# A change to a kernel

A Trainium2 kernel in raw Bass. Each change is traced through the code before it is run; then its result is given, and at the end why.

## The inputs

From the reference program:

~~~python
kernel_name = 'mk_adaln_d1_jaxref_r8_ed8d82'
~~~

The reference program's inputs, by name, type and shape:

~~~text
L0_attn_x: float32 [1, 1024, 256]
L0_attn_Wq: float32 [256, 256]
L0_attn_bq: float32 [256]
L0_attn_Wk: float32 [256, 256]
L0_attn_bk: float32 [256]
L0_attn_Wv: float32 [256, 256]
L0_attn_bv: float32 [256]
L0_attn_Wo: float32 [256, 256]
L0_attn_bo: float32 [256]
L0_attn_slopes: float32 [16]
L0_ffn_router_w: float32 [16, 256]
L0_ffn_expert_bias: float32 [16]
L0_ffn_gate_proj: float32 [16, 256, 224]
L0_ffn_up_proj: float32 [16, 256, 224]
L0_ffn_down_proj: float32 [16, 224, 256]
L0_c: float32 [1, 256]
L0_wmod: float32 [256, 1536]
~~~

## The kernel

This version passes the check below. Parts that the changes do not touch are left out, as marked.

~~~python
from contextlib import ExitStack
import numpy as np
import concourse.bass as bass
from concourse import mybir
F32 = mybir.dt.float32
BF16 = mybir.dt.bfloat16
U32 = mybir.dt.uint32
I32 = mybir.dt.int32
ALU = mybir.AluOpType
ACT = mybir.ActivationFunctionType
AX_X = mybir.AxisListType.X
P = 128
T = 1024
NT = T // P
E = 256
KE = E // P
H = 16
D = E // H
G = 4
QG = T // G
H_LOOP = 14
N_SUM = H_LOOP * NT
CH = 512
NCH = T // CH
TC = CH // P
NU = NCH * NT
LN_EPS = 1e-5
GATE_MIN = 0.25
HT = P // D
Q_PARTS = (0, 1, 0, 1, 2, 0)
K_PARTS = (0, 0, 1, 1, 0, 2)
R_MX = 4 * D
R_QK = 6 * D
R_AL = 6 * TC
R_M = 2
R_ALL = R_QK + R_AL + R_M
W_DIST = T + (NT - 1) * P
DIST0 = (NT - 1) * P
SLOTS = 2
D_SLOTS = 4
H_ACT = 3
C_EXP = 7
N_PROJ = {(-2, 1): 2, (-2, 2): 2, (-2, 3): 2, (-1, 0): 2}
NX = 16
TOPK = 4
INTER = 224
IH = INTER // 2
WARM_LOAD = 14
WARM_GATHER = 10
NTAB = 48
OWN_DVE = (0, 2, 4, 6)
SUM_DVE = (0, 1, 3, 4, 6, 7)
SUM_POOL = (2, 5)
MAX_TILES = (T * TOPK + NX * (P - 1)) // P
def host_constants():
    def bf16_bits(a):
        return (np.ascontiguousarray(a, np.float32).view(np.uint32) >> 16).astype(np.uint16)
# ... lines 58 to 85 left out
def on_partitions(ap, n):
    return bass.AP(ap.tensor, ap.offset, [[0, n]] + [list(a) for a in ap.ap])
def adaln_block(nc, a, out):
    with ExitStack() as ctx:
        def sb(name, shape, dt=F32):
            return ctx.enter_context(nc.sbuf_tensor(name, shape, dt))
        def sem(name):
            return ctx.enter_context(nc.semaphore(name))
        def dram(name, shape, dt):
            return nc.dram_tensor(name, shape, dt, kind="Internal").ap()
# ... lines 96 to 98 left out
        os_rows = dram("os_rows", [H_LOOP, 2 * D, T], F32)
        inv_rows = dram("inv_rows", [H_LOOP, T], F32)
# ... lines 101 to 106 left out
        def carver(flat):
            used = [0]
            def carve(shape, dt=F32):
                n = int(np.prod(shape[1:])) * (1 if dt in (F32, U32, I32) else 2) // (1 if dt in (F32, U32, I32) else 4)
                v = flat[0:shape[0], used[0]:used[0] + n]
                used[0] += n
                assert used[0] <= flat.shape[1]
                v = v if dt == F32 else v.bitcast(dt)
                names = "abcdef"[:len(shape) - 1]
                return v.rearrange(f"p ({' '.join(names)}) -> p {' '.join(names)}",
                                   **{c: m for c, m in zip(names[1:], shape[2:])}) if len(shape) > 2 else v
            return carve
# ... lines 119 to 175 left out
        sum_c = sb("sum_c", [N_SUM, P])
        attT = sb("attT", [P, KE, T])
        inv = hT
# ... lines 179 to 192 left out
        before = late([P, NT, NX])
# ... lines 194 to 226 left out
        ps = ctx.enter_context(nc.psum_tensor("ps", [P, 8, CH], F32))
# ... lines 228 to 261 left out
        raw_mod = sem("raw_mod")
        qk_first = sem("qk_first")
        qk_rest = sem("qk_rest")
        qk_second = sem("qk_second")
        qk_split = sem("qk_split")
        qk_head = [sem(f"qk_head{h}") for h in range(2)]
        qk_stored = [sem(f"qk_stored{n}") for n in range(3)]
        qk_terms = sem("qk_terms")
        mx_in = [sem(f"mx_in{s}") for s in range(2)]
        al_done = sem("al_done")
        al_stored = sem("al_stored")
        v_done = sem("v_done")
        st_in = [sem(f"st_in{s}") for s in range(SLOTS)]
        al_ld = [sem(f"al_ld{s}") for s in range(SLOTS)]
# ... lines 276 to 291 left out
        o_stored = [sem("o_stored0"), sem("o_stored1")]
        sums_in = sem("sums_in")
        sums_done = sem("sums_done")
        inv_stored = sem("inv_stored")
        att_in = sem("att_in")
# ... lines 297 to 349 left out
        WQ, WK, MODA, XT, Q0, K0, WV, WO, MODB, GATE, V0, Q1, K1 = 0, 1, 2, 3, 7, 9, 11, 12, 13, 14, 15, 19, 21
        N_GROUPS = 23
        emptied_by = (["dve"] * 3 + ["act", "dve"] * 2 + ["act"] * 16)
        bank_of = [0, 1, 2, 3, 4, 5, 6, 7, 2, 3, 4, 5, 6, 2, 3, 4, 5, 6, 7, 4, 5, 6, 4]
        def count(group, engine):
            return sum(e == engine for e in emptied_by[:group + 1])
        def wait_emptied(eng, group):
            s = dve_evac if emptied_by[group] == "dve" else act_evac
            eng.wait_ge(s, count(group, emptied_by[group]))
        def settle(eng):
            eng.sem_inc(settled, 1)
        def at(i, c, k=1):
            return k * (4 * i + c)
        def steps(step):
            for c in range(-2, H):
                step(c)
        def maxima(c, p):
            g, q = (c + 1, 6) if p == 0 else (c + 2, 2 * p - 2)
            return (g, q) if 0 <= g < H else None
        def own_unit(j):
            return NCH * j + j // TC
        def tiles(eng, tile, first, last):
            for k in range(first, 8):
                tile(0, k)
            with eng.Fori(2, MAX_TILES // 4) as i:
                for c in range(4):
                    tile(i, c)
            for k in range(MAX_TILES // 4 * 4, last):
                tile(MAX_TILES // 4, k - MAX_TILES // 4 * 4)
        def store_term(eng, w, f, first, last, g):
            rows, part = ((q_rows, Q_PARTS[g]), (k_rows, K_PARTS[g]))[w]
            return eng.dma_start(rows[first:last, D * g:D * g + D, :],
                                 qk_part[D * first - P * f:D * last - P * f, w, f, part, :])
        @block.sync
        def _(sp):
# ... lines 385 to 389 left out
            def load_w(n):
                w = a[("Wq", "Wk", "Wv", "Wo")[n]]
                sp.dma_start(w_raw[:, n], w.rearrange("(k p) e -> p k e", p=P)).then_inc(w_in[n], 16)
# ... lines 393 to 399 left out
            sp.dma_start(rw_raw, a["router_w"]).then_inc(router_in, 16)
            sp.dma_start(q_st[R_QK:R_QK + R_AL], a["query_rows"].bitcast(BF16).unsqueeze(1).broadcast_to([R_AL, SLOTS, T])).then_inc(rows_in, 16)
            sp.dma_start(k_st[R_QK + R_AL:R_ALL].rearrange("p c s n -> p (c s) n"),
                         a["one_rows"].bitcast(BF16).unsqueeze(1).broadcast_to([R_M, NCH * SLOTS, T])).then_inc(rows_in, 16)
            def store_head(h, w):
                rows, p0 = (q_rows, k_rows)[w], D * h
                for k in range(2):
                    src = (qk_part[p0:p0 + D, 0, 0, 0:2, :] if w == 0 else
                           qk_part[p0:p0 + D, 1, 0, k:k + 1, :].broadcast_to([D, 2, T]))
                    sp.dma_start(rows[h, 2 * D * k:2 * D * k + 2 * D, :].rearrange("(g r) t -> r g t", g=2),
                                 src).then_inc(qk_head[h], 16)
            def store_terms(n, first, last, terms):
                for w in range(2):
                    for g in terms:
                        store_term(sp, w, 0, first, last, g).then_inc(qk_stored[n], 16)
            def load_max(g):
                for r in range(2):
                    sp.dma_start(qx[R_MX * r:R_MX * r + R_MX, g % 2, :], q_rows[g, 0:R_MX, :]).then_inc(mx_in[g % 2], 16)
                    sp.dma_start(kx[R_MX * r:R_MX * r + R_MX, g % 2, :],
                                 k_rows[g, 0:R_MX, CH * r:CH * r + CH]).then_inc(mx_in[g % 2], 16)
            def load_st(h):
                s = h % SLOTS
                sp.dma_start(q_st[0:R_QK, s, :], q_rows[h]).then_inc(st_in[s], 16)
                for ch in range(NCH):
                    sp.dma_start(k_st[0:R_QK, ch, s, :], k_rows[h]).then_inc(st_in[s], 16)
            def load_al(h):
                s = h % SLOTS
                for ch in range(NCH):
                    sp.dma_start(k_st[R_QK:R_QK + R_AL, ch, s, :],
                                 al_rows[:, h * NT + ch * TC:h * NT + ch * TC + TC, :]).then_inc(al_ld[s], 16)
# ... lines 430 to 439 left out
            sp.wait_ge(sign_done, 1)
            sp.dma_start(al_rows.rearrange("g r n -> r g n"), al_part[:]).then_inc(al_stored, 16)
            sp.wait_ge(qk_stored[0], 16 * 4)
            load_st(0)
            sp.wait_ge(al_stored, 16)
            load_al(0)
            load_st(1)
            load_al(1)
            def store_o(h):
                sp.wait_ge(o_evac, h + 1)
                sp.dma_start(os_rows[h].rearrange("r (g n) -> g r n", g=G), o_sb[:, h % 2, :]).then_inc(o_stored[h % 2], 16)
            def place_rows(g):
                sp.wait_ge(m_done, g + 1)
                for r in range(R_M):
                    to = R_QK + R_AL + r
                    sp.dma_start(q_st[to:to + 1, g % SLOTS, :].rearrange("p (i x) -> p i x", i=NT),
                                 m_row[:, r, :]).then_inc(m_in, 16)
            def step(c):
                if c == H - 2:
                    store_o(c - 1)
                if 2 <= c + 1 < H:
                    if c == 1:
                        sp.wait_ge(qk_stored[1], 16 * 4)
                    if c + 1 == HT:
                        sp.wait_ge(qk_stored[2], 16 * 12)
                    sp.wait_ge(st_ready, NU * c)
                    load_st(c + 1)
                    load_al(c + 1)
                if 0 <= c - 1 < H_LOOP - 1:
                    store_o(c - 1)
                if 0 <= c + 1 < H:
                    place_rows(c + 1)
                if 2 <= c + 3 < H:
                    if c == -1:
                        sp.wait_ge(qk_terms, 16 * 8)
                    if c + 3 == HT:
                        sp.wait_ge(qk_stored[2], 16 * 12)
                    sp.wait_ge(max_used, NT * c + 2 * NT)
                    load_max(c + 3)
                if c == -1:
                    sp.wait_ge(qk_split, 4)
                    store_terms(1, 2, HT, (4, 5))
            steps(step)
            for hf in range(NCH):
                sp.wait_ge(xn_done[hf], TC)
                sp.dma_start(xn_rows.rearrange("(t p) e -> p t e", p=P)[:, TC * hf:TC * hf + TC, :],
                             xn[:, TC * hf:TC * hf + TC, :]).then_inc(xn_stored, 16)
            for s in range(4):
# ... lines 488 to 498 left out
        def _(act):
            calls = [0]
            def call_table(func):
                calls[0] += 1
                act.activation(table_call[:, calls[0]:calls[0] + 1], table_call[:, 0:1], func)
# ... lines 504 to 518 left out
            def evac_qk(n, g, w, f, ch):
                act.wait_ge(pe_group, g + 1)
                if n >= 2:
                    act.wait_ge(qk_rest, n - 1)
                bias = q_bias_s[:, f:f + 1] if w == 0 else qk_bias[:, 1, f:f + 1]
                act.activation(qk_f[:, n % 2], ps[:, bank_of[g], :], ACT.Identity, bias=bias,
                               scale=D ** -0.5 if w == 0 else 1.0).then_inc(act_evac, 1)
                act.wait_ge(act_evac, count(g, "act"))
                act.copy(qk_part[:, w, f, 0, CH * ch:CH * ch + CH], qk_f[:, n % 2]).then_inc(qk_first, 1)
            def second_part(n, w, f, ch):
                act.wait_ge(qk_rest, n + 1)
                act.copy(qk_part[:, w, f, 1, CH * ch:CH * ch + CH], qk_r[:, n % 2]).then_inc(qk_second, 1)
            def make_bias_t(h):
                if h >= 2:
                    act.wait_ge(max_used, NT * h - NT)
                w = W_DIST // 3
                for third in range(3):
                    act.activation(bias_t[:, h % 2, w * third:w * third + w], dist[:, w * third:w * third + w], ACT.Identity,
                                   scale=slopes[:, h:h + 1]).then_inc(bias_a_done, 1)
# ... lines 538 to 551 left out
            act.copy(gates[:].rearrange("p g e -> p (g e)"), ps[:, bank_of[GATE], :]).then_inc(act_evac, 1)
            for g in range(4):
                act.wait_ge(pe_group, V0 + g + 1)
                act.copy(v_all[:, 2 * g:2 * g + 2, :].rearrange("p t e -> p (t e)"), ps[:, bank_of[V0 + g], :]).then_inc(act_evac, 1)
                act.wait_ge(qk_second, 4)
                for w in range(2):
                    store_term(act, w, 0, 2, HT, g).then_inc(qk_terms, 16)
            make_bias_t(1)
            call_table(ACT.Exp)
            for n in range(4, 8):
                evac_qk(n, Q1 + n - 4, (n - 4) // 2, 1, n % 2)
                if 4 < n < 7:
                    second_part(n - 1, (n - 5) // 2, 1, (n - 1) % 2)
            def part_rows(g):
                act.wait_ge(mT_ready, g + 1)
                if g >= 1:
                    act.wait_ge(m_done, g)
                act.copy(m_f[:], ps_m).then_inc(m_copied, 1)
            part_rows(0)
            second_part(6, 1, 1, 0)
            second_part(7, 1, 1, 1)
            def step(c):
                for u in range(NU):
                    j, ch = u // NCH, u % NCH
                    if c >= 0:
                        if j in OWN_DVE and u == own_unit(j):
                            act.wait_ge(own_done, len(OWN_DVE) * c + OWN_DVE.index(j) + 1)
                        else:
                            act.wait_ge(st_ready, NU * c + u + 1)
                        if ch == 0 and 4 * c + (j - 4) // 2 + 1 > 0:
                            act.wait_ge(pv_done, 4 * c + (j - 4) // 2 + 1)
                        act.activation(probs[:, j % 4, CH * ch:CH * ch + CH], ps_st[(NU * c + u) % 3],
                                       ACT.Exp).then_inc(exp_done, 1)
                    if u == 1 and c >= 1:
                        evac_o(c - 1)
                    if u == 3 and 1 <= c + 1 < H:
                        part_rows(c + 1)
                if c == -1:
                    make_bias_t(2)
            def evac_o(h):
                act.wait_ge(pv_done, 4 * h + 4)
                if h >= 2:
                    act.wait_ge(o_stored[h % 2], 16 * (h // 2))
                act.copy(o_sb[:, h % 2, :], ps_o).then_inc(o_evac, 1)
            steps(step)
            evac_o(H - 1)
            def root(hf):
                act.wait_ge(var2_done, hf + 1)
                act.activation(std[:, TC * hf:TC * hf + TC], std[:, TC * hf:TC * hf + TC], ACT.Sqrt).then_inc(std2_done, 1)
            call_table(ACT.Sqrt)
            act.wait_ge(turned, 1)
            act.copy(attT[P - 2 * D:P, 1, 0:CH], ps_turn[0]).then_inc(att_act, 1)
            root(0)
            act.wait_ge(rstd2_done, 1)
# ... lines 606 to 644 left out
        def _(pool):
# ... lines 646 to 658 left out
            def make_bias_p(h):
                pool.wait_ge(max_used, NT * h - NT)
                pool.tensor_scalar(bias_t[:, h % 2, :], dist[:], slopes[:, h:h + 1], None, ALU.mult).then_inc(bias_p_done, 1)
            def make_bias_d(h):
                if h >= D_SLOTS:
                    pool.wait_ge(exp_done, NU * (h - D_SLOTS + 1))
                pool.tensor_scalar(bias_d[:, h % D_SLOTS, :], dist[:, DIST0:DIST0 + P], slopes[:, h:h + 1], None,
                                   ALU.mult).then_inc(bias_d_done, 1)
            def stage_v(h):
                if h >= 2:
                    pool.wait_ge(pv_done, 4 * h - 4)
                pool.tensor_copy(v_st[:, h % 2, :, 0:D], v_all[:, :, D * h:D * h + D]).then_inc(v_staged, 1)
            chain = [0]
            def link(ins):
                chain[0] += 1
                ins.then_inc(pool_chain, 1)
                pool.wait_ge(pool_chain, chain[0])
# ... lines 676 to 679 left out
            link(pool.tensor_tensor(al_rest[:], al_key[:], al_part[:, 0, :], ALU.subtract))
            def third_part(n, w, f, ch):
                pool.wait_ge(qk_second, n + 1)
                pool.tensor_tensor(qk_part[:, w, f, 2, CH * ch:CH * ch + CH], qk_r[:, n % 2],
                                   qk_part[:, w, f, 1, CH * ch:CH * ch + CH], ALU.subtract).then_inc(qk_split, 1)
            def rest_of(n, w, f, ch):
                pool.wait_ge(qk_first, n + 1)
                pool.wait_ge(qk_split, n - 1)
                pool.tensor_tensor(qk_r[:, n % 2], qk_f[:, n % 2], qk_part[:, w, f, 0, CH * ch:CH * ch + CH],
                                   ALU.subtract).then_inc(qk_rest, 1)
# ... lines 690 to 701 left out
                                          v_bias[:].unsqueeze(1).broadcast_to([P, 2, E]), ALU.add)
                last.then_inc(v_done, 1)
            pool.wait_ge(v_init, 2)
            pool.wait_ge(v_done, 4)
            stage_v(0)
            stage_v(1)
            for n in range(4, 8):
                rest_of(n, (n - 4) // 2, 1, n % 2)
                if n > 4:
                    third_part(n - 1, (n - 5) // 2, 1, (n - 1) % 2)
            def split_rows(g):
                pool.wait_ge(m_copied, g + 1)
                if g >= 1:
                    pool.wait_ge(m_in, 16 * R_M * g)
                link(pool.tensor_copy(m_row[:, 0, :], m_f[:]))
                pool.tensor_tensor(m_row[:, 1, :], m_f[:], m_row[:, 0, :], ALU.subtract).then_inc(m_done, 1)
            split_rows(0)
            third_part(7, 1, 1, 1)
            pool.wait_ge(raw_mod, 1)
            pool.tensor_scalar(modc[:, 3, :], modc[:, 3, :], 1.0, None, ALU.add).then_inc(raw_mod, 1)
            def gate_signs():
                pool.wait_ge(act_evac, count(GATE, "act"))
                link(pool.tensor_scalar(gsign[:], gates[:], 0.0, 2.0, ALU.is_ge, ALU.mult))
                link(pool.tensor_scalar(gsign[:], gsign[:], -1.0, None, ALU.add))
            def gate_sizes():
                link(pool.tensor_tensor(gabs[:], gates[:], gsign[:], ALU.mult))
                link(pool.tensor_scalar(gabs[:], gabs[:], GATE_MIN, None, ALU.max))
            def gate_output():
                link(pool.tensor_tensor(gates[:], gabs[:], gsign[:], ALU.mult))
                pool.wait_ge(act_evac, count(WO, "act"))
                pool.tensor_tensor(wo_sb[:], wT[:, 3], gates[:, 0:1, :].broadcast_to([P, KE, E]), ALU.mult).then_inc(wo_done, 1)
            def add_o_bias():
                link(pool.tensor_tensor(o_bias[:], o_bias[:], gates[:, 0, :], ALU.mult))
                pool.wait_ge(xh_done, NT)
                pool.tensor_tensor(x_sb[:], x_sb[:], o_bias[:].unsqueeze(1).broadcast_to([P, NT, E]), ALU.add).then_inc(xg_done, 1)
            def load_expert(n):
                for half, name in enumerate(("gate_proj", "up_proj")):
                    pool.dma_start(w_gu[:, n:n + 1, :, INTER * half:INTER * half + INTER],
                                   a[name][n:n + 1].rearrange("x (k p) n -> p x k n", p=P)).then_inc(w_done, 16)
                pool.dma_start(w_dn[0:IH, n:n + 1, :, :],
                               a["down_proj"][n:n + 1].rearrange("x (k p) n -> p x k n", p=IH)).then_inc(w_done, 16)
            def join_heads():
                for s in range(2):
                    pool.wait_ge(o_stored[s], 16 * H_LOOP // 2)
                half = P // D
                pool.dma_start(sum_c[:], os_rows[:, D, :].rearrange("h (a n) -> h a n", n=P)).then_inc(sums_in, 16)
                pool.dma_start(attT[:, 0, :], os_rows[0:half, 0:D, :]).then_inc(att_in, 16)
                pool.dma_start(attT[0:D * (H_LOOP - half), 1, :], os_rows[half:H_LOOP, 0:D, :]).then_inc(att_in, 16)
                pool.wait_ge(sums_done, 1)
                pool.dma_start(inv_rows.rearrange("h (a n) -> (h a) n", n=P), sum_c[:]).then_inc(inv_stored, 16)
                pool.wait_ge(inv_stored, 16)
                for k, (first, last) in enumerate(((0, half), (half, H_LOOP))):
                    pool.dma_start(inv[0:(last - first) * D, k, :],
                                   inv_rows[first:last].unsqueeze(1).broadcast_to([last - first, D, T])).then_inc(att_in, 16)
            def step(c):
                if 1 <= c and c + 1 < H:
                    stage_v(c + 1)
                if 0 <= c and c + 3 < H:
                    make_bias_d(c + 3)
                if 1 <= c + 1 < H:
                    split_rows(c + 1)
                if 0 <= c and c + 3 < H:
                    make_bias_p(c + 3)
                if 0 <= c < 3:
                    pool.wait_ge(qk_split, 8)
                    for w in range(2):
                        for g in (2 * c, 2 * c + 1):
                            store_term(pool, w, 1, HT, H, g).then_inc(qk_stored[2], 16)
                if c == 3:
                    gate_signs()
                if c == 4:
                    gate_sizes()
                if c == 5:
                    gate_output()
                if c == 6:
                    add_o_bias()
                if c == C_EXP:
                    for h in range(2):
                        pool.wait_ge(qk_head[h], 16 * 4)
                    for n in range(3):
                        pool.wait_ge(qk_stored[n], 16 * (4, 4, 12)[n])
                    pool.wait_ge(qk_terms, 16 * 8)
                    pool.wait_ge(al_stored, 16)
                    pool.wait_ge(wo_done, 1)
                    pool.wait_ge(pe_group, N_GROUPS)
                if c == H - 2:
                    join_heads()
                for n in range(first_expert(c), first_expert(c + 1)):
                    load_expert(n)
            def first_expert(c):
                return max(0, min(c, H - 3) - C_EXP) + max(0, c - H + 3) * 3
            steps(step)
            load_expert(H - 1)
            pool.wait_ge(tab_done, 1)
            pool.wait_ge(xn_stored, 32)
            def gather(n):
                if n >= 4:
                    pool.wait_ge(xgT_ready, n - 3)
                pool.indirect_dma_start(xg[:, n % 4, :], None, xn_rows,
                                        bass.IndirectOffsetOnAxis(ap=tab_i[:, n, 0:1].bitcast(U32), axis=0),
                                        bounds_check=T - 1, oob_is_err=False).then_inc(gathered[n % 4], 16)
            def scatter(n):
                pool.wait_ge(y_evac, n + 1)
                pool.indirect_dma_start(z_rows, bass.IndirectOffsetOnAxis(ap=tab_i[:, n, 1:2].bitcast(U32), axis=0),
                                        y_sb[:, n % 4, :], None, bounds_check=TOPK * T - 1,
                                        oob_is_err=False).then_inc(scattered[n % 4], 16)
# ... lines 808 to 824 left out
        def _(dve):
# ... lines 826 to 828 left out
            def link(ins):
                chain[0] += 1
                ins.then_inc(dve_chain, 1)
                dve.wait_ge(dve_chain, chain[0])
# ... lines 833 to 855 left out
            dve.tensor_copy(al_part[:, 3:6, :].rearrange("p g (j n) -> p g j n", n=P),
                            sign_part[:].unsqueeze(3).broadcast_to([P, 3, NT, P])).then_inc(sign_done, 1)
            dve.wait_ge(pe_group, MODA + 1)
            dve.tensor_copy(modc[:, 0:2, :].rearrange("p m k -> p (m k)"), ps[:, bank_of[MODA], 0:2 * KE]).then_inc(dve_evac, 1)
# ... lines 860 to 862 left out
            for ch in range(NCH):
                g = XT + KE * ch + 1
                dve.wait_ge(pe_group, g + 1)
                dve.tensor_scalar(hT[:, 1, CH * ch:CH * ch + CH], ps[:, bank_of[g], :], modc[:, 1, 1:2], modc[:, 0, 1:2],
                                  ALU.mult, ALU.add).then_inc(dve_evac, 1)
            dve.tensor_copy(cond_bc[:], cond_silu[:].unsqueeze(2).broadcast_to([P, KE, P])).then_inc(bc_done, 1)
            dve.wait_ge(consts_in, 16 * 4)
            dve.tensor_scalar(q_bias_s[:], qk_bias[:, 0, :], D ** -0.5, None, ALU.mult).then_inc(q_bias_done, 1)
# ... lines 871 to 878 left out
                dve.tensor_copy(qk_part[:, w, 0, 1, CH * ch:CH * ch + CH], qk_r[:, n % 2]).then_inc(qk_second, 1)
            def step(c):
                for p in range(NT // 2):
                    both = maxima(c, p)
                    if both:
                        row_max(*both)
                    if c >= 0:
                        own_tile(c, 2 * p)
                    if both:
                        row_max(both[0], both[1] + 1)
                    if c == H - 2 and p == 3:
                        invert_sums()
                    if c == H - 1 and p == 2:
                        normalise_last(H - 2)
                    if c == H - 1 and p == 3:
                        dve.wait_ge(att_in, 16 * 4)
                        normalise(slice(0, P), 0)
                        normalise(slice(0, P - 2 * D), 1)
            def row_max(g, q):
                n = NT * g + q
                if q == 0:
                    if g < H_ACT:
                        dve.wait_ge(bias_a_done, 3 * g + 3)
                    else:
                        dve.wait_ge(bias_p_done, g - H_ACT + 1)
                dve.wait_ge(max_ready, n + 1)
                off = DIST0 - P * q
                dve.tensor_tensor_reduce(
                    junk[:, n % 2, :], ps_max[n % 2].rearrange("p b n -> p (b n)"), bias_t[:, g % 2, off:off + T], 1.0, -3.0e38,
                    ALU.add, ALU.max, mx[:, g % 2, q:q + 1]).then_inc(max_used, 1)
            def own_tile(c, j):
                u, t = own_unit(j), j % TC
                bank = ps_st[(NU * c + u) % 3]
                if j == OWN_DVE[0]:
                    dve.wait_ge(bias_d_done, c + 1)
                dve.wait_ge(st_ready, NU * c + u + 1)
                dve.tensor_tensor(bank[:, t * P:t * P + P], bank[:, t * P:t * P + P], bias_d[:, c % D_SLOTS, :],
                                  ALU.add).then_inc(own_done, 1)
            def invert_sums():
                dve.wait_ge(sums_in, 16)
                dve.reciprocal(sum_c[:], sum_c[:]).then_inc(sums_done, 1)
            def normalise_last(h):
                dve.wait_ge(ot_ready, h - H_LOOP + 1)
                link(dve.reciprocal(rsum[:], ps_ot[:, :, :, D]))
                n = D * (h - H_LOOP)
                dve.tensor_tensor(attn_l[:, :, :, n:n + D], ps_ot[:, :, :, 0:D],
                                  rsum[:].unsqueeze(3).broadcast_to([P, 2, G, D]), ALU.mult).then_inc(att_last, 1)
            def normalise(rows, k):
                dve.tensor_tensor(attT[rows, k, :], attT[rows, k, :], inv[rows, k, :], ALU.mult).then_inc(att_done, 1)
            steps(step)
            normalise_last(H - 1)
            dve.wait_ge(turned, 2)
            dve.tensor_copy(attT[P - 2 * D:P, 1, CH:T], ps_turn[1]).then_inc(att_dve, 1)
            dve.wait_ge(xg_done, 1)
            def residual(t):
                dve.wait_ge(y1_ready, t + 1)
                dve.tensor_tensor(x_sb[:, t, :], ps[:, y1_banks[t % 4], 0:E], x_sb[:, t, :], ALU.add).then_inc(x2_done, 1)
                dve.wait_ge(x2_done, t + 1)
                dve.bn_stats(stats[:, t, :], x_sb[:, t, :]).then_inc(stats_done, 1)
            def variance(hf):
                dve.wait_ge(stats_done, TC * hf + TC)
                for n in range(TC * hf, TC * hf + TC):
                    last = dve.bn_aggr(mv[:, n, :], stats[:, n, :])
                link(last)
                dve.tensor_scalar(std[:, TC * hf:TC * hf + TC], mv[:, TC * hf:TC * hf + TC, 1], LN_EPS, None,
                                  ALU.add).then_inc(var2_done, 1)
# ... lines 945 to 962 left out
            def consts(n):
                col[0] += n
                return route[:, col[0] - n:col[0]]
# ... lines 966 to 1062 left out
        def _(pe):
            def group(g):
                b = bank_of[g]
                if b in bank_of[:g]:
                    wait_emptied(pe, max(n for n in range(g) if bank_of[n] == b))
                return ps[:, b, :]
            def transpose_w(w, g):
                pe.wait_ge(w_in[w], 16)
                b = group(g)
                for k in range(KE):
                    for f in range(KE):
                        last = pe.transpose(b[:, k * E + f * P:k * E + f * P + P],
                                            w_raw[:, w, f, k * P:k * P + P], ident[:])
                last.then_inc(pe_group, 1)
            def modulations(b, first, n):
                for m in range(KE * n):
                    for k in range(KE):
                        o = (KE * first + m) * P
                        last = pe.matmul(b[:, m:m + 1], wmod[:, k, o:o + P], cond_silu[:, k:k + 1],
                                         start=(k == 0), stop=(k == KE - 1))
                return last
            def project_t(g, w, f, ch, k):
                b = group(g) if k == 0 else ps[:, bank_of[g], :]
                ins = pe.matmul(b, wT[:, w, k, f * P:f * P + P], hT[:, k, CH * ch:CH * ch + CH],
                                start=(k == 0), stop=(k == KE - 1))
                if k == KE - 1:
                    ins.then_inc(pe_group, 1)
# ... lines 1090 to 1115 left out
            def keep_warm(n, bank):
                for _ in range(n):
                    pe.matmul(ps[:, bank, :], junk[:, 0, 0:P], junk[:, 1, 0:CH], start=True, stop=True)
# ... lines 1119 to 1144 left out
            def project_rest(count):
                for s in range(projected[0], projected[0] + count):
                    n, k = s // KE, s % KE
                    project_t(Q1 + n, n // NCH, 1, n % NCH, k)
                projected[0] += count
            def step(c):
                if c == 0:
                    pe.wait_ge(act_evac, count(N_GROUPS - 1, "act"))
                    pe.wait_ge(rows_in, 16 * 2)
                    pe.wait_ge(late_in, 16 * 3)
                for p in range(NT // 2):
                    both = maxima(c, p)
                    if both:
                        scores(*both)
                        scores(both[0], both[1] + 1)
                    if p == 1 and 0 <= c + 1 < H:
                        rows_t(c + 1)
                    if c < 0:
                        project_rest(N_PROJ.get((c, p), 0))
                    if c >= 0:
                        scores_t(c, 2 * p, 0)
                        scores_t(c, 2 * p, 1)
                        scores_t(c, 2 * p + 1, 0)
                    if p == 0 and c >= 1:
                        sum_pv(c - 1, 3)
                    elif p >= 1 and c >= 0:
                        sum_pv(c, p - 1)
                    if c >= 0:
                        scores_t(c, 2 * p + 1, 1)
                    if c == H - 1 and p == 1:
                        merge_o(H - 2)
            def scores(g, q):
                n, s = NT * g + q, g % 2
                if n == 0:
# ... lines 1179 to 1188 left out
            def scores_t(c, j, ch):
                s, u = c % SLOTS, NCH * j + ch
                n = NU * c + u
                if u == 0:
                    pe.wait_ge(st_in[s], 48 * (c // SLOTS) + 48)
                    pe.wait_ge(m_in, 16 * R_M * (c + 1))
                    pe.wait_ge(al_ld[s], 32 * (c // SLOTS) + 32)
                    pe.wait_ge(bias_d_done, c + 1)
                if n >= 3:
                    pe.wait_ge(exp_done, n - 2)
                own = u == own_unit(j) and j not in OWN_DVE
                for g in range(G):
                    r = j * P + 32 * g
                    last = pe.matmul(ps_st[n % 3][32 * g:32 * g + 32, :], k_st[0:R_ALL, ch, s, r:r + 32],
                                     q_st[0:R_ALL, s, CH * ch:CH * ch + CH], start=True, stop=not own)
                if own:
                    t = j % TC
                    for g in range(G):
                        last = pe.matmul(ps_st[n % 3][32 * g:32 * g + 32, t * P:t * P + P], ident[:, 32 * g:32 * g + 32],
                                         bias_d[:, c % D_SLOTS, :], start=False, stop=True)
                last.then_inc(st_ready, 1)
            def sum_pv(c, pair):
                if pair == 0:
                    pe.wait_ge(v_staged, c + 1)
                    pe.wait_ge(m_copied, min(H, c + 2))
                    if c >= 1:
                        pe.wait_ge(o_evac, c)
                pe.wait_ge(exp_done, NU * c + 4 * pair + 4)
                for j in (2 * pair, 2 * pair + 1):
                    for g in range(G):
                        last = pe.matmul(ps_o[32 * g:32 * g + 32], v_st[:, c % 2, j, :], probs[:, j % 4, QG * g:QG * g + QG],
                                         start=(j == 0), stop=(j == NT - 1))
                last.then_inc(pv_done, 1)
            def rows_t(g):
                pe.wait_ge(max_used, NT * g + NT)
                if g == 0:
                    pe.wait_ge(act_evac, count(V0 + 3, "act"))
                elif g >= 2:
                    pe.wait_ge(o_evac, g - 1)
                pe.transpose(ps_m, mx[:, g % 2, :], ident[:]).then_inc(mT_ready, 1)
            def merge_o(h):
                pe.wait_ge(o_evac, h + 1)
                if h == H - 1:
                    pe.wait_ge(att_last, 1)
                for b in range(2):
                    last = pe.matmul(ps_ot[:, b].rearrange("p g d -> p (g d)"), o_sb[:, h % 2, P * b:P * b + P], pick,
                                     start=True, stop=True)
                last.then_inc(ot_ready, 1)
            def project_o(t, k):
                return pe.matmul(ps[:, y1_banks[t % 4], 0:E], attT[:, k, t * P:t * P + P], wo_sb[:, k, :],
                                 start=(k == 0), stop=(k == KE - 1))
            steps(step)
            sum_pv(H - 1, 3)
            pe.wait_ge(wo_done, 1)
            pe.wait_ge(att_done, 1)
            for t in range(3):
                project_o(t, 0)
            merge_o(H - 1)
            pe.wait_ge(att_last, 2)
            for t in range(NT):
                g, b = t // 2, t % 2
                last = pe.matmul(ps_turn[t // TC][:, t % TC * P:t % TC * P + P], attn_l[:, b, g, :], ident[:],
                                 start=True, stop=True)
                if t % TC == TC - 1:
# ... lines 1253 to 1296 left out
            def expert(i, c):
                return pe.value_load(exp_i[0:1, bass.ds(at(i, c), 1)], min_val=0, max_val=NX - 1)
# ... lines 1299 to 1340 left out
_INPUTS = {"x": "L0_attn_x", "Wq": "L0_attn_Wq", "Wk": "L0_attn_Wk", "Wv": "L0_attn_Wv", "Wo": "L0_attn_Wo",
# ... lines 1342 to 1345 left out
def kernel(**inputs):
# ... lines 1347 to 1352 left out
    aps = {n: nc.dram_tensor(f"in_{n}", v.shape, mybir.dt.from_np(v.dtype), kind="ExternalInput").ap()
           for n, v in arrays.items()}
    out = nc.dram_tensor("out_0", (T, E), F32, kind="ExternalOutput").ap()
# ... lines 1356 to 1359 left out
~~~

## The check

Each version is built for the chip and then run in the instruction-level simulator with its race detector on. The run must end, and the outputs must be finite and agree with the reference within bounds. A version can fail by a data race, a semaphore race, a deadlock, NaN or inf, wrong values, a read of memory that it has not written, or a refusal by the build. The simulator fills memory that was never written with NaN and refuses most reads of bytes that still belong to an earlier tile. The race detector takes semaphore waits and drains, with what follows from them, as order. Queue order serves between TensorE's matmuls and transposes, except in the row-tile case below; on another engine it does not order a compute instruction's write after an earlier compute instruction's read, whatever the distance. It also counts as data races, when nothing orders them, two engines on one PSUM bank and 32-partition quadrant, reads included; two matmuls from different row tiles of one tiling mode into one bank and quadrant; and two Pool instructions in which different Q7 cores both read or both write the same 16 partitions, the cores being counted from each operand's start partition. A wait on an engine's compute instruction covers its earlier compute instructions. Most reads of SBUF or PSUM bytes last written under another tensor's name are refused, padding included.

## Change 1, to the kernel above

~~~diff
--- before.py
+++ after.py
@@ -265,8 +265,8 @@
         qk_second = sem("qk_second")
         qk_split = sem("qk_split")
         qk_head = [sem(f"qk_head{h}") for h in range(2)]
-        qk_stored = [sem(f"qk_stored{n}") for n in range(3)]
-        qk_terms = sem("qk_terms")
+        qk_stored = [sem(f"qk_stored{n}") for n in range(4)]
+        qk_terms = [sem(f"qk_terms{n}") for n in range(3)]
         mx_in = [sem(f"mx_in{s}") for s in range(2)]
         al_done = sem("al_done")
         al_stored = sem("al_stored")
@@ -366,6 +366,8 @@
         def maxima(c, p):
             g, q = (c + 1, 6) if p == 0 else (c + 2, 2 * p - 2)
             return (g, q) if 0 <= g < H else None
+        def own_by_dve(c, j):
+            return j in OWN_DVE and (c < H - 1 or j < 4)
         def own_unit(j):
             return NCH * j + j // TC
         def tiles(eng, tile, first, last):
@@ -443,8 +445,6 @@
             load_st(0)
             sp.wait_ge(al_stored, 16)
             load_al(0)
-            load_st(1)
-            load_al(1)
             def store_o(h):
                 sp.wait_ge(o_evac, h + 1)
                 sp.dma_start(os_rows[h].rearrange("r (g n) -> g r n", g=G), o_sb[:, h % 2, :]).then_inc(o_stored[h % 2], 16)
@@ -454,14 +454,32 @@
                     to = R_QK + R_AL + r
                     sp.dma_start(q_st[to:to + 1, g % SLOTS, :].rearrange("p (i x) -> p i x", i=NT),
                                  m_row[:, r, :]).then_inc(m_in, 16)
+            def join_heads():
+                for s in range(2):
+                    sp.wait_ge(o_stored[s], 16 * H_LOOP // 2)
+                half = P // D
+                sp.dma_start(sum_c[:], os_rows[:, D, :].rearrange("h (a n) -> h a n", n=P)).then_inc(sums_in, 16)
+                sp.dma_start(attT[:, 0, :], os_rows[0:half, 0:D, :]).then_inc(att_in, 16)
+                sp.dma_start(attT[0:D * (H_LOOP - half), 1, :], os_rows[half:H_LOOP, 0:D, :]).then_inc(att_in, 16)
+            def join_inverses():
+                sp.wait_ge(sums_done, 1)
+                sp.dma_start(inv_rows.rearrange("h (a n) -> (h a) n", n=P), sum_c[:]).then_inc(inv_stored, 16)
+                sp.wait_ge(inv_stored, 16)
+                half = P // D
+                for k, (first, last) in enumerate(((0, half), (half, H_LOOP))):
+                    sp.dma_start(inv[0:(last - first) * D, k, :],
+                                 inv_rows[first:last].unsqueeze(1).broadcast_to([last - first, D, T])).then_inc(att_in, 16)
             def step(c):
                 if c == H - 2:
                     store_o(c - 1)
                 if 2 <= c + 1 < H:
                     if c == 1:
                         sp.wait_ge(qk_stored[1], 16 * 4)
+                    if c == 3:
+                        sp.wait_ge(qk_terms[1], 16 * 8)
+                        sp.wait_ge(qk_stored[3], 16 * 4)
                     if c + 1 == HT:
-                        sp.wait_ge(qk_stored[2], 16 * 12)
+                        sp.wait_ge(qk_stored[2], 16 * 4)
                     sp.wait_ge(st_ready, NU * c)
                     load_st(c + 1)
                     load_al(c + 1)
@@ -471,14 +489,22 @@
                     place_rows(c + 1)
                 if 2 <= c + 3 < H:
                     if c == -1:
-                        sp.wait_ge(qk_terms, 16 * 8)
+                        sp.wait_ge(qk_terms[0], 16 * 8)
+                    if c == 1:
+                        sp.wait_ge(qk_terms[1], 16 * 8)
                     if c + 3 == HT:
-                        sp.wait_ge(qk_stored[2], 16 * 12)
+                        sp.wait_ge(qk_terms[2], 16 * 8)
                     sp.wait_ge(max_used, NT * c + 2 * NT)
                     load_max(c + 3)
                 if c == -1:
+                    load_st(1)
+                    load_al(1)
                     sp.wait_ge(qk_split, 4)
-                    store_terms(1, 2, HT, (4, 5))
+                    store_terms(1, 2, 4, (4, 5))
+                if c == H - 2:
+                    join_heads()
+                if c == H - 1:
+                    join_inverses()
             steps(step)
             for hf in range(NCH):
                 sp.wait_ge(xn_done[hf], TC)
@@ -555,26 +581,26 @@
                 act.copy(v_all[:, 2 * g:2 * g + 2, :].rearrange("p t e -> p (t e)"), ps[:, bank_of[V0 + g], :]).then_inc(act_evac, 1)
                 act.wait_ge(qk_second, 4)
                 for w in range(2):
-                    store_term(act, w, 0, 2, HT, g).then_inc(qk_terms, 16)
+                    store_term(act, w, 0, 2, 4, g).then_inc(qk_terms[0], 16)
             make_bias_t(1)
             call_table(ACT.Exp)
-            for n in range(4, 8):
-                evac_qk(n, Q1 + n - 4, (n - 4) // 2, 1, n % 2)
-                if 4 < n < 7:
-                    second_part(n - 1, (n - 5) // 2, 1, (n - 1) % 2)
             def part_rows(g):
                 act.wait_ge(mT_ready, g + 1)
                 if g >= 1:
                     act.wait_ge(m_done, g)
                 act.copy(m_f[:], ps_m).then_inc(m_copied, 1)
-            part_rows(0)
-            second_part(6, 1, 1, 0)
+            for n in range(4, 8):
+                evac_qk(n, Q1 + n - 4, (n - 4) // 2, 1, n % 2)
+                if n == 6:
+                    part_rows(0)
+                if n > 4:
+                    second_part(n - 1, (n - 5) // 2, 1, (n - 1) % 2)
             second_part(7, 1, 1, 1)
             def step(c):
                 for u in range(NU):
                     j, ch = u // NCH, u % NCH
                     if c >= 0:
-                        if j in OWN_DVE and u == own_unit(j):
+                        if own_by_dve(c, j) and u == own_unit(j):
                             act.wait_ge(own_done, len(OWN_DVE) * c + OWN_DVE.index(j) + 1)
                         else:
                             act.wait_ge(st_ready, NU * c + u + 1)
@@ -705,17 +731,18 @@
             pool.wait_ge(v_done, 4)
             stage_v(0)
             stage_v(1)
-            for n in range(4, 8):
-                rest_of(n, (n - 4) // 2, 1, n % 2)
-                if n > 4:
-                    third_part(n - 1, (n - 5) // 2, 1, (n - 1) % 2)
             def split_rows(g):
                 pool.wait_ge(m_copied, g + 1)
                 if g >= 1:
                     pool.wait_ge(m_in, 16 * R_M * g)
                 link(pool.tensor_copy(m_row[:, 0, :], m_f[:]))
                 pool.tensor_tensor(m_row[:, 1, :], m_f[:], m_row[:, 0, :], ALU.subtract).then_inc(m_done, 1)
-            split_rows(0)
+            for n in range(4, 8):
+                if n == 6:
+                    split_rows(0)
+                rest_of(n, (n - 4) // 2, 1, n % 2)
+                if n > 4:
+                    third_part(n - 1, (n - 5) // 2, 1, (n - 1) % 2)
             third_part(7, 1, 1, 1)
             pool.wait_ge(raw_mod, 1)
             pool.tensor_scalar(modc[:, 3, :], modc[:, 3, :], 1.0, None, ALU.add).then_inc(raw_mod, 1)
@@ -740,19 +767,6 @@
                                    a[name][n:n + 1].rearrange("x (k p) n -> p x k n", p=P)).then_inc(w_done, 16)
                 pool.dma_start(w_dn[0:IH, n:n + 1, :, :],
                                a["down_proj"][n:n + 1].rearrange("x (k p) n -> p x k n", p=IH)).then_inc(w_done, 16)
-            def join_heads():
-                for s in range(2):
-                    pool.wait_ge(o_stored[s], 16 * H_LOOP // 2)
-                half = P // D
-                pool.dma_start(sum_c[:], os_rows[:, D, :].rearrange("h (a n) -> h a n", n=P)).then_inc(sums_in, 16)
-                pool.dma_start(attT[:, 0, :], os_rows[0:half, 0:D, :]).then_inc(att_in, 16)
-                pool.dma_start(attT[0:D * (H_LOOP - half), 1, :], os_rows[half:H_LOOP, 0:D, :]).then_inc(att_in, 16)
-                pool.wait_ge(sums_done, 1)
-                pool.dma_start(inv_rows.rearrange("h (a n) -> (h a) n", n=P), sum_c[:]).then_inc(inv_stored, 16)
-                pool.wait_ge(inv_stored, 16)
-                for k, (first, last) in enumerate(((0, half), (half, H_LOOP))):
-                    pool.dma_start(inv[0:(last - first) * D, k, :],
-                                   inv_rows[first:last].unsqueeze(1).broadcast_to([last - first, D, T])).then_inc(att_in, 16)
             def step(c):
                 if 1 <= c and c + 1 < H:
                     stage_v(c + 1)
@@ -762,11 +776,22 @@
                     split_rows(c + 1)
                 if 0 <= c and c + 3 < H:
                     make_bias_p(c + 3)
-                if 0 <= c < 3:
+                if c == -1:
+                    for g in range(4):
+                        for w in range(2):
+                            store_term(pool, w, 0, 4, HT, g).then_inc(qk_terms[1], 16)
+                if c == 0:
+                    for g in range(4, 6):
+                        for w in range(2):
+                            store_term(pool, w, 0, 4, HT, g).then_inc(qk_stored[3], 16)
+                if 1 <= c < 4:
                     pool.wait_ge(qk_split, 8)
+                    for g in ((0, 1), (2,), (3,))[c - 1]:
+                        for w in range(2):
+                            store_term(pool, w, 1, HT, H, g).then_inc(qk_terms[2], 16)
+                if 4 <= c < 6:
                     for w in range(2):
-                        for g in (2 * c, 2 * c + 1):
-                            store_term(pool, w, 1, HT, H, g).then_inc(qk_stored[2], 16)
+                        store_term(pool, w, 1, HT, H, c).then_inc(qk_stored[2], 16)
                 if c == 3:
                     gate_signs()
                 if c == 4:
@@ -778,20 +803,20 @@
                 if c == C_EXP:
                     for h in range(2):
                         pool.wait_ge(qk_head[h], 16 * 4)
+                    for n in range(4):
+                        pool.wait_ge(qk_stored[n], 16 * 4)
                     for n in range(3):
-                        pool.wait_ge(qk_stored[n], 16 * (4, 4, 12)[n])
-                    pool.wait_ge(qk_terms, 16 * 8)
+                        pool.wait_ge(qk_terms[n], 16 * 8)
                     pool.wait_ge(al_stored, 16)
                     pool.wait_ge(wo_done, 1)
                     pool.wait_ge(pe_group, N_GROUPS)
-                if c == H - 2:
-                    join_heads()
                 for n in range(first_expert(c), first_expert(c + 1)):
                     load_expert(n)
             def first_expert(c):
-                return max(0, min(c, H - 3) - C_EXP) + max(0, c - H + 3) * 3
+                return max(0, min(c, H - 3) - C_EXP) + 3 * (c >= H - 2)
             steps(step)
-            load_expert(H - 1)
+            for n in range(first_expert(H), H):
+                load_expert(n)
             pool.wait_ge(tab_done, 1)
             pool.wait_ge(xn_stored, 32)
             def gather(n):
@@ -882,18 +907,12 @@
                     both = maxima(c, p)
                     if both:
                         row_max(*both)
-                    if c >= 0:
+                    if c >= 0 and own_by_dve(c, 2 * p):
                         own_tile(c, 2 * p)
                     if both:
                         row_max(both[0], both[1] + 1)
                     if c == H - 2 and p == 3:
                         invert_sums()
-                    if c == H - 1 and p == 2:
-                        normalise_last(H - 2)
-                    if c == H - 1 and p == 3:
-                        dve.wait_ge(att_in, 16 * 4)
-                        normalise(slice(0, P), 0)
-                        normalise(slice(0, P - 2 * D), 1)
             def row_max(g, q):
                 n = NT * g + q
                 if q == 0:
@@ -926,6 +945,10 @@
             def normalise(rows, k):
                 dve.tensor_tensor(attT[rows, k, :], attT[rows, k, :], inv[rows, k, :], ALU.mult).then_inc(att_done, 1)
             steps(step)
+            normalise_last(H - 2)
+            dve.wait_ge(att_in, 16 * 4)
+            normalise(slice(0, P), 0)
+            normalise(slice(0, P - 2 * D), 1)
             normalise_last(H - 1)
             dve.wait_ge(turned, 2)
             dve.tensor_copy(attT[P - 2 * D:P, 1, CH:T], ps_turn[1]).then_inc(att_dve, 1)
@@ -1165,11 +1188,13 @@
                         scores_t(c, 2 * p, 0)
                         scores_t(c, 2 * p, 1)
                         scores_t(c, 2 * p + 1, 0)
+                    if c >= H - 2 and p >= 1:
+                        scores_t(c, 2 * p + 1, 1)
                     if p == 0 and c >= 1:
                         sum_pv(c - 1, 3)
                     elif p >= 1 and c >= 0:
                         sum_pv(c, p - 1)
-                    if c >= 0:
+                    if 0 <= c < H - 2 or c >= 0 and p == 0:
                         scores_t(c, 2 * p + 1, 1)
                     if c == H - 1 and p == 1:
                         merge_o(H - 2)
@@ -1196,7 +1221,7 @@
                     pe.wait_ge(bias_d_done, c + 1)
                 if n >= 3:
                     pe.wait_ge(exp_done, n - 2)
-                own = u == own_unit(j) and j not in OWN_DVE
+                own = u == own_unit(j) and not own_by_dve(c, j)
                 for g in range(G):
                     r = j * P + 32 * g
                     last = pe.matmul(ps_st[n % 3][32 * g:32 * g + 32, :], k_st[0:R_ALL, ch, s, r:r + 32],
@@ -1238,11 +1263,11 @@
                 return pe.matmul(ps[:, y1_banks[t % 4], 0:E], attT[:, k, t * P:t * P + P], wo_sb[:, k, :],
                                  start=(k == 0), stop=(k == KE - 1))
             steps(step)
-            sum_pv(H - 1, 3)
             pe.wait_ge(wo_done, 1)
             pe.wait_ge(att_done, 1)
             for t in range(3):
                 project_o(t, 0)
+            sum_pv(H - 1, 3)
             merge_o(H - 1)
             pe.wait_ge(att_last, 2)
             for t in range(NT):
~~~

### Trace

1. Hunks in order.
- Semaphores: `qk_stored` grows to 4, `qk_terms` becomes 3.
- `own_by_dve` is new: at c = 15 only j = 0, 2 stay on DVE.
- SP: `load_st(1)`/`load_al(1)` move to c = -1. `join_heads` moves from Pool to SP c = 14, and a new `join_inverses` runs at c = 15. Waits and `store_terms` ranges change.
- ACT: `store_term` covers heads 2..3, and `part_rows(0)` sits inside the evac loop at n = 6.
- Pool: `split_rows(0)` runs at n = 6, `join_heads` is gone, the stores are split over c = -1..5, and the expert schedule changes.
- DVE: `normalise_last(14)` and both `normalise` calls move after the loop.
- PE: at c >= 14 one `scores_t` moves ahead of `sum_pv`; `own` changes; `sum_pv(H - 1, 3)` moves behind three `project_o`.

2. Store counts.
- `qk_terms[0]`: ACT, 4 g × 2 w = 8 DMAs, heads 2..3.
- `qk_terms[1]`: Pool c = -1, 8 DMAs, heads 4..7, g 0..3.
- `qk_stored[3]`: Pool c = 0, g 4, 5, 4 DMAs.
- `qk_terms[2]`: c = 1 gives 4, c = 2 gives 2, c = 3 gives 2, so 8.
- `qk_stored[2]`: c = 4 and c = 5 give 2 each, so 4.
- `qk_stored[1]`: `store_terms(1, 2, 4, (4, 5))` gives 4.

Every wait asks for the full total (`16 * 8` or `16 * 4`), so no partial DMA count is trusted. The source rows, `D * first - P * f`, are partitions 32:64, 64:128 and 0:128, all in bounds.

3. Does a load read DRAM rows before they land?
- `load_max(g)` takes rows 0:64, that is g 0..3. `load_max(2)` at c = -1 has `qk_terms[0]`, `load_max(4)` at c = 1 has `qk_terms[1]`, `load_max(8)` at c = 5 has `qk_terms[2]`.
- `load_st(2)` at c = 1 has `qk_stored[1]`. `load_st(4)` at c = 3 waits `qk_terms[1]` and `qk_stored[3]`. `load_st(8)` at c = 7 waits `qk_stored[2]`, and `qk_terms[2]` was waited for at c = 5.

All heads are covered. `load_st(1)` follows the `qk_stored[0]` wait as before and is needed first by `scores_t(1, ...)`, much later.

4. Do Pool's early stores read finished `qk_part`? At c = -1 with f = 0, parts 0 and 1 are needed. Pool has already waited for `qk_first` up to 8 in `rest_of` and `qk_second` 8 in `third_part(7)`. At c = 0, part 2 (`Q_PARTS[4]`, `K_PARTS[5]`) was written by Pool itself, which needs a completion wait or an explicit drain. `rest_of(7, ...)` carries `pool.wait_ge(qk_split, n - 1)` = 6, covering n = 0..3. For f = 1, `pool.wait_ge(qk_split, 8)` stands at c = 1. That closes.

5. Can the moved `part_rows(0)`/`split_rows(0)` lock up?
- ACT order: evac4, evac5, second4, evac6, part_rows(0), second5, evac7, second6, second7.
- Pool order: rest4, rest5, third4, split_rows(0), rest6, third5, rest7, third6, third7.
- evac6 needs `qk_rest` 5 (rest4). third4 needs `qk_second` 5 (second4). split_rows(0) needs `m_copied` 1. second5 needs `qk_rest` 6 (rest5). rest6 needs `qk_first` 7 and `qk_split` 5 (third4). evac7 needs `qk_rest` 6.
- part_rows(0) needs `rows_t(0)` at PE c = -1, p = 1. PE passes its last projection at c = -1, p = 0. Group 22 is on bank 4, whose previous holder is group 19, emptied by evac4, which is already issued.

There is no cycle. The reuse of `qk_f` and `qk_r` keeps its waits.

6. PE reorder at c = 14, 15. Unit u needs exp of u-3; exp of j = 4 needs `pv_done` 4c+1, and of j = 6 needs 4c+2.
- p = 1: u = 7 needs exp of u = 4 (j = 2), which needs 4c, from `sum_pv(c - 1, 3)` at p = 0.
- p = 2: u = 11 needs exp of u = 8 (j = 4), and `sum_pv(c, 0)` was issued at p = 1.
- p = 3: u = 15 needs exp of u = 12 (j = 6), and `sum_pv(c, 1)` was issued at p = 2.

Each unit is issued once, in increasing u, because the second condition is `0 <= c < H - 2 or c >= 0 and p == 0`.

7. Own tiles at c = 15. ACT waits 61 and 62 of `own_done` for j = 0, 2; DVE gives 60 + 2. For j = 4, 6 PE adds `bias_d` under `own`, with `stop=not own`, as it does for odd j; `bias_d_done` 16 is waited at u = 0. All three engines use the same predicate, so no wait is orphaned.

8. `join_heads` on SP. At c = 14 `store_o(13)` comes first, then `load_st(15)` and `place_rows(15)`, then `o_stored` 112 each: seven stores per parity. `place_rows(15)` needs `split_rows(15)`, fed by ACT c = 14 u = 3; nothing there needs DVE's `invert_sums`. `invert_sums` at DVE c = 14, p = 3 feeds `sums_done` for SP c = 15.

Does `inv = hT` lose an order, since Pool's `pe_group` wait went with the old place? SP has passed `sp.wait_ge(st_ready, NU * c)` with c = 14; that PE instruction is later than every `project_t`, so PE's reads of `hT` are covered, and through them the evacuations that wrote it.

9. Tail. PE now waits `att_done` 1 before `sum_pv(15, 3)`. The chain is: `normalise`, `att_in` 64 (SP c = 15), and `ot_ready` 1 from `merge_o(14)` at c = 15, p = 1, which needs `o_evac` 15. ACT does `evac_o(14)` at u = 1, needing `pv_done` 60, issued at p = 0. No link needs `sum_pv(15, 3)`. Then `merge_o(15)` waits `o_evac` 16 and `att_last` 1, and `normalise_last(15)` rewrites `rsum` only after `ot_ready` 2, which follows `att_last` 1, so that write after read is ordered.

10. Does `project_o(0..2, 0)` hit a PSUM bank still being read? The old `sum_pv(15, 3)` in front waited for every exp; now `ps_st` may still be read by ACT. The Trainium skill's PSUM page makes any two engines in one bank and quadrant a collision. `y1_banks` and the `ps_*` views are left out. In the passing code these three ran beside `evac_o(15)`, so they avoid `ps_o`. `ps_max` spans four banks, is free after c = 14, and DVE's last reads there precede `att_done`; `ps_ot`, written while `ps_st` is live, plausibly takes one, which leaves three. The printed lines show no conflict; it stays a residual risk.

11. Experts. `first_expert`: 13 gives 6, 14 and later give 9. The loop loads 0..8 and the tail `range(9, 16)` the rest, each once and in order, all after the `C_EXP` waits, which name every renamed semaphore in full. Dropping `join_heads` from Pool removes waits on `o_stored` and `sums_done`; nothing printed ties experts 9..15 to them.

12. Weighing: counts, cycles and buffer reuse close. The riskiest new access is the early `project_o` beside the last exps. `pe.wait_ge(att_done, 1)` orders it after DVE's reads; its separation from `ps_st` rests on unseen bank numbers. The forecast is a pass.

Verdict before the run: it passes the check (chance of passing: 80 in 100).

### Result

The version passed the check. It also gave the right result on a Trainium2 chip.

## Why change 1 passed

A near version failed with a semaphore race:

~~~text
SemaphoreRace: SP (I-207) waits for semaphore $140 qk_stored2 >= 128, which can be met by Pool (I-1521) (incremented it to 16), Pool (I-1522) (incremented it to 32), Pool (I-1523) (incremented it to 48), Pool (I-1524) (incremented it to 64), Pool (I-1537) (incremented it to 80), Pool (I-1538) (incremented it to 96), Pool (I-1551) (incremented it to 112), Pool (I-1552) (incremented it to 128) and also by Pool (I-1537) (incremented it to 80), Pool (I-1538) (incremented it to 96), Pool (I-1551) (incremented it to 112), Pool (I-1552) (incremented it to 128), Pool (I-1569) (incremented it to 144), Pool (I-1570) (incremented it to 160), Pool (I-1586) (incremented it to 176), Pool (I-1587) (increme [cut]
~~~

From that version to this one:

~~~diff
--- before.py
+++ after.py
@@ -267,5 +267,5 @@
         qk_head = [sem(f"qk_head{h}") for h in range(2)]
         qk_stored = [sem(f"qk_stored{n}") for n in range(4)]
-        qk_terms = [sem(f"qk_terms{n}") for n in range(2)]
+        qk_terms = [sem(f"qk_terms{n}") for n in range(3)]
         mx_in = [sem(f"mx_in{s}") for s in range(2)]
         al_done = sem("al_done")
@@ -480,5 +480,5 @@
                         sp.wait_ge(qk_stored[3], 16 * 4)
                     if c + 1 == HT:
-                        sp.wait_ge(qk_stored[2], 16 * 12)
+                        sp.wait_ge(qk_stored[2], 16 * 4)
                     sp.wait_ge(st_ready, NU * c)
                     load_st(c + 1)
@@ -494,5 +494,5 @@
                         sp.wait_ge(qk_terms[1], 16 * 8)
                     if c + 3 == HT:
-                        sp.wait_ge(qk_stored[2], 16 * 8)
+                        sp.wait_ge(qk_terms[2], 16 * 8)
                     sp.wait_ge(max_used, NT * c + 2 * NT)
                     load_max(c + 3)
@@ -789,5 +789,5 @@
                     for g in ((0, 1), (2,), (3,))[c - 1]:
                         for w in range(2):
-                            store_term(pool, w, 1, HT, H, g).then_inc(qk_stored[2], 16)
+                            store_term(pool, w, 1, HT, H, g).then_inc(qk_terms[2], 16)
                 if 4 <= c < 6:
                     for w in range(2):
@@ -805,6 +805,6 @@
                         pool.wait_ge(qk_head[h], 16 * 4)
                     for n in range(4):
-                        pool.wait_ge(qk_stored[n], 16 * (4, 4, 12, 4)[n])
-                    for n in range(2):
+                        pool.wait_ge(qk_stored[n], 16 * 4)
+                    for n in range(3):
                         pool.wait_ge(qk_terms[n], 16 * 8)
                     pool.wait_ge(al_stored, 16)
~~~

The fragile place is SP's wait before `load_max(8)`, at c = 5. Pool stores terms g 0..3 at c = 1..3 (4 + 2 + 2 = 8 DMAs) and terms 4, 5 at c = 4, 5 (2 + 2 = 4). This version counts the first eight on `qk_terms[2]` and the last four on `qk_stored[2]`. So `sp.wait_ge(qk_terms[2], 16 * 8)` and `sp.wait_ge(qk_stored[2], 16 * 4)` each ask for everything their semaphore ever receives, and one set of increments can meet each.

The near version put all twelve on `qk_stored[2]` and waited there for `16 * 8`. The message says so: 128 is met by I-1521 to I-1524, I-1537, I-1538, I-1551 and I-1552. It is also met by a set that starts at I-1537 and runs on to I-1569, I-1570, I-1586 and I-1587, likely the stores of terms 4 and 5. When increments of those later stores help to fill the count, some of the first four stores may still be in flight when `load_max` reads their rows.

The rule is the message's: different increments must not be able to meet a wait. The Trainium skill's DMA page gives the mechanism: DMAs finish unordered, and a later one can fill a shared semaphore's count. The near version on a chip: not run.

The trace in hindsight. Step 2 decided it: it recounted 8, 8, 4, 8, 4 and 4 DMAs and closed with "so no partial DMA count is trusted", which is exactly what the near version broke with 128 out of 192. Step 11 added that Pool's `C_EXP` waits take the renamed semaphores in full. Step 10 rested on left-out lines (`y1_banks` and the `ps_*` views) and on a guess that `ps_ot` "plausibly takes one". The pass settles that doubt for the checker: no bank conflict was reported for the early `project_o`. The chip run gave the right result too.

To carry over. When DMAs are regrouped so that a consumer waits for only some of them, check that each wait asks for the total its semaphore can have received by then, leaving out increments ordered after the ones it counts. A partial count on a semaphore shared with later, unordered DMAs can be filled by those.
